# A change to a kernel

A Trainium2 kernel in Tile. Each change is traced through the code before it is run; then its result is given, and at the end why.

## The reference

~~~python
import numpy as np
import jax
import jax.numpy as jnp
def _softmax(x, axis=-1):
    return jax.nn.softmax(x, axis=axis)
def _gelu(x):
    return jax.nn.gelu(x, approximate=True)
def _silu(x):
    return jax.nn.silu(x)
def _sigmoid(x):
    return jax.nn.sigmoid(x)
def _layernorm(x, axis=-1, eps=1e-05):
    m = jnp.mean(x, axis=axis, keepdims=True)
    v = jnp.var(x, axis=axis, keepdims=True)
    return (x - m) / jnp.sqrt(v + eps)
def _scatter_add(tgt, idx, src, axis=0):
    return tgt.at[idx].add(src)
def _segment_sum(src, seg, n):
    return jax.ops.segment_sum(src, seg, n)
kernel_name = 'mk_flamingo_gated_d1_seqx_r8_866368'
def setup_inputs(seed: int=0):
    np.random.seed(seed)
    _w = jnp.asarray
    def _rec_inputs():
        import jax
        import jax.numpy as jnp
        _rk = jax.random.key(seed)
        x = -0.0002928 + 1 * jax.random.normal(jax.random.fold_in(_rk, 1), (8, 256, 128), jnp.float32)
        _lenS = 256 - jax.random.randint(jax.random.fold_in(_rk, 7), (8,), 0, max(1, 256 // 4) + 1, jnp.int32)
        _lenS2 = 1601 - jax.random.randint(jax.random.fold_in(_rk, 8), (8,), 0, max(1, 1601 // 4) + 1, jnp.int32)
        _ctx_1024P = jax.random.normal(jax.random.fold_in(_rk, 11), (8, 16, 128), jnp.float32)
        _ctx_1024c = jax.random.dirichlet(jax.random.fold_in(_rk, 511), 0.3 * jnp.ones((16,), jnp.float32), (8, 1601))
        _ctx_1024t = jnp.einsum('bsk,bkd->bsd', _ctx_1024c, _ctx_1024P)
        _ctx_1024t = _ctx_1024t * jax.lax.rsqrt(jnp.mean(jnp.square(_ctx_1024t)) + 1e-12) * 0.953939
        ctx_1024 = -1.39393e-06 + 0.999914 * (_ctx_1024t + 0.3 * jax.random.normal(jax.random.fold_in(_rk, 611), (8, 1601, 128), jnp.float32))
        _validS = jnp.arange(256)[None, :] < _lenS[:, None]
        _validS2 = jnp.arange(1601)[None, :] < _lenS2[:, None]
        _causal = jnp.tril(jnp.ones((256, 256), dtype=bool))
        mask_BxS2_bf0 = jnp.logical_not(jnp.ones((8, 1601), dtype=bool))
        _g = jax.random.normal(jax.random.fold_in(_rk, 9001), (2, 1), jnp.float32)
        _g = jnp.sign(_g) * jnp.maximum(jnp.abs(_g), 1.0) + (_g == 0) * 1.0
        g_xattn = _g[0]
        g_ffn = _g[1]
        return (x, ctx_1024, mask_BxS2_bf0, g_xattn, g_ffn)
    x, ctx_1024, mask_BxS2_bf0, g_xattn, g_ffn = _rec_inputs()
    def _L0_xattn_setup():
        import jax, jax.numpy as jnp
        import numpy as np
        B, S, D = (2, 256, 128)
        H, DK, DV = (16, 64, 64)
        NEG_INF = -1e+30
        key = jax.random.key(seed)
        ks = jax.random.split(key, 12)
        s = 0.02
        return {'queries': jax.random.normal(ks[0], (B, S, D), jnp.float32), 'keys': jax.random.normal(ks[1], (B, S, D), jnp.float32), 'values': jax.random.normal(ks[2], (B, S, D), jnp.float32), 'mask': jnp.zeros((B, S), dtype=bool), 'Wq': jax.random.normal(ks[3], (D, H * DK), jnp.float32) * s, 'bq': jnp.zeros((H * DK,), jnp.float32), 'Wk': jax.random.normal(ks[4], (D, H * DK), jnp.float32) * s, 'bk': jnp.zeros((H * DK,), jnp.float32), 'Wv': jax.random.normal(ks[5], (D, H * DV), jnp.float32) * s, 'bv': jnp.zeros((H * DV,), jnp.float32), 'Wo': jax.random.normal(ks[6], (H * DV, D), jnp.float32) * s, 'bo': jnp.zeros((D,), jnp.float32)}
    _L0_xattn_all = _L0_xattn_setup()
    _L0_xattn_in = {k: v for k, v in _L0_xattn_all.items() if k in ('Wq', 'bq', 'Wk', 'bk', 'Wv', 'bv', 'Wo', 'bo')}
    del _L0_xattn_all
    def _L0_ffn_setup():
        import jax, jax.numpy as jnp
        import numpy as np
        E, D, H = (8, 128, 512)
        B, S = (4, 512)
        TEMPERATURE = 1.0
        key = jax.random.key(seed)
        ks = jax.random.split(key, 7)
        sc = 0.02
        return {'x': jax.random.normal(ks[0], (B, S, D), dtype=jnp.float32), 'W1': jax.random.normal(ks[1], (E, D, H), dtype=jnp.float32) * sc, 'b1': jax.random.normal(ks[2], (E, H), dtype=jnp.float32) * sc, 'W2': jax.random.normal(ks[3], (E, H, D), dtype=jnp.float32) * sc, 'b2': jax.random.normal(ks[4], (E, D), dtype=jnp.float32) * sc, 'Wr': jax.random.normal(ks[5], (D, E), dtype=jnp.float32) * sc, 'br': jax.random.normal(ks[6], (E,), dtype=jnp.float32) * sc}
    _L0_ffn_all = _L0_ffn_setup()
    _L0_ffn_in = {k: v for k, v in _L0_ffn_all.items() if k in ('W1', 'b1', 'W2', 'b2', 'Wr', 'br')}
    del _L0_ffn_all
    return {'x': x, 'ctx_1024': ctx_1024, 'mask_BxS2_bf0': mask_BxS2_bf0, 'g_xattn': g_xattn, 'g_ffn': g_ffn, 'L0_xattn_Wq': _L0_xattn_in['Wq'], 'L0_xattn_bq': _L0_xattn_in['bq'], 'L0_xattn_Wk': _L0_xattn_in['Wk'], 'L0_xattn_bk': _L0_xattn_in['bk'], 'L0_xattn_Wv': _L0_xattn_in['Wv'], 'L0_xattn_bv': _L0_xattn_in['bv'], 'L0_xattn_Wo': _L0_xattn_in['Wo'], 'L0_xattn_bo': _L0_xattn_in['bo'], 'L0_ffn_W1': _L0_ffn_in['W1'], 'L0_ffn_b1': _L0_ffn_in['b1'], 'L0_ffn_W2': _L0_ffn_in['W2'], 'L0_ffn_b2': _L0_ffn_in['b2'], 'L0_ffn_Wr': _L0_ffn_in['Wr'], 'L0_ffn_br': _L0_ffn_in['br']}
def reference(x, ctx_1024, mask_BxS2_bf0, g_xattn, g_ffn, L0_xattn_Wq, L0_xattn_bq, L0_xattn_Wk, L0_xattn_bk, L0_xattn_Wv, L0_xattn_bv, L0_xattn_Wo, L0_xattn_bo, L0_ffn_W1, L0_ffn_b1, L0_ffn_W2, L0_ffn_b2, L0_ffn_Wr, L0_ffn_br):
    import jax
    import jax.numpy as jnp
    def _L0_xattn_ref(queries, keys, values, mask, Wq, bq, Wk, bk, Wv, bv, Wo, bo):
        import jax, jax.numpy as jnp
        import numpy as np
        B, S, D = (2, 256, 128)
        H, DK, DV = (16, 64, 64)
        NEG_INF = -1e+30
        b, sq, _ = queries.shape
        sk = keys.shape[1]
        q = (queries @ Wq + bq).reshape(b, sq, H, DK).transpose(0, 2, 1, 3)
        k = (keys @ Wk + bk).reshape(b, sk, H, DK).transpose(0, 2, 1, 3)
        v = (values @ Wv + bv).reshape(b, sk, H, DV).transpose(0, 2, 1, 3)
        scores = jnp.einsum('bhqd,bhkd->bhqk', q, k) / jnp.sqrt(jnp.float32(DK))
        scores = jnp.where(mask[:, None, None, :], NEG_INF, scores)
        causal = jnp.triu(jnp.ones((sq, sk), dtype=bool), k=1)
        scores = jnp.where(causal[None, None], NEG_INF, scores)
        attn = jax.nn.softmax(scores, axis=-1)
        out = jnp.einsum('bhqk,bhkd->bhqd', attn, v)
        out = out.transpose(0, 2, 1, 3).reshape(b, sq, H * DV)
        return out @ Wo + bo
    def _L0_ffn_ref(x, W1, b1, W2, b2, Wr, br):
        import jax, jax.numpy as jnp
        import numpy as np
        E, D, H = (8, 128, 512)
        B, S = (4, 512)
        TEMPERATURE = 1.0
        routing_logits = (x @ Wr + br) / TEMPERATURE
        routing_probs = jax.nn.softmax(routing_logits, axis=-1)
        indices = jnp.argmax(routing_probs, axis=-1)
        out = jnp.zeros_like(x)
        num_experts = W1.shape[0]
        for i in range(num_experts):
            mask = (indices == i).astype(x.dtype)[..., None]
            xi = x * mask
            h = jax.nn.relu(xi @ W1[i] + b1[i])
            out = out + (h @ W2[i] + b2[i])
        return out
    x = x + jnp.tanh(g_xattn[0]) * _L0_xattn_ref(_layernorm(x, axis=-1), ctx_1024, ctx_1024, mask_BxS2_bf0, L0_xattn_Wq, L0_xattn_bq, L0_xattn_Wk, L0_xattn_bk, L0_xattn_Wv, L0_xattn_bv, L0_xattn_Wo, L0_xattn_bo)
    x = x + jnp.tanh(g_ffn[0]) * _L0_ffn_ref(_layernorm(x, axis=-1), L0_ffn_W1, L0_ffn_b1, L0_ffn_W2, L0_ffn_b2, L0_ffn_Wr, L0_ffn_br)
    return x
_drawn_inputs = setup_inputs
def setup_inputs(seed=0):
    import zlib
    import numpy as np
    out = dict(_drawn_inputs(seed))
    spreads = {'L0_xattn_bq': (0.0, 0.8),
     'L0_xattn_bk': (0.0, 0.8),
     'L0_xattn_bv': (0.0, 0.1),
     'L0_xattn_bo': (0.0, 0.1)}
    factors = {'L0_xattn_Wq': 8.0, 'L0_xattn_Wk': 8.0, 'L0_ffn_b1': 3.915, 'L0_ffn_br': 2.689}
    for name, (base, spread) in spreads.items():
        noise = np.random.default_rng([zlib.crc32(name.encode()), seed]).standard_normal(out[name].shape)
        drawn = base * np.exp(spread * noise) if base else spread * noise
        out[name] = jnp.asarray(drawn.astype(out[name].dtype))
    for name, factor in factors.items():
        out[name] = (out[name] * factor).astype(out[name].dtype)
    return out
~~~

## The kernel

This version passes the check below.

~~~python
from contextlib import ExitStack
import concourse.bass as bass
import concourse.tile as tile
from concourse import mybir
from concourse.masks import make_identity
from concourse._compat import with_exitstack
F32 = mybir.dt.float32
BF16 = mybir.dt.bfloat16
U8 = mybir.dt.uint8
I32 = mybir.dt.int32
AF = mybir.ActivationFunctionType
ALU = mybir.AluOpType
AX = mybir.AxisListType
PSUM = bass.MemoryType.PSUM
P = 128
B, S, D = 8, 256, 128
SK = 1601
H, DK = 16, 64
E, FF = 8, 512
NPAIR = B // 2
NC = H // 2
NHC = FF // P
EPS = 1e-5
NEG = -1e30
NEG_ALL = -1e29
N = B * S
NT = N // P
NDYN = NT - 1
ROW = 264
WROW = 1156
AT_C, AT_B1 = FF, FF + D
U0, K0, K1, U1, SW = 1, 2, 130, 386, 387
@with_exitstack
def tile_gated_xattn_moe(
    ctx: ExitStack,
    tc: tile.TileContext,
    x, cx, mask, g_x, g_f, wq, bq, wk, bk, wv, bv, wo, bo, w1, b1, w2, b2, wr, br, out,
):
    nc = tc.nc
    const = ctx.enter_context(tc.tile_pool(name="const", bufs=1))
    p1 = ctx.enter_context(tc.tile_pool(name="p1", bufs=1))
    p2 = ctx.enter_context(tc.tile_pool(name="p2", bufs=2))
    p4 = ctx.enter_context(tc.tile_pool(name="p4", bufs=4))
    p5 = ctx.enter_context(tc.tile_pool(name="p5", bufs=5))
    ps_s = ctx.enter_context(tc.tile_pool(name="ps_s", bufs=2, space=PSUM))
    ps_t = ctx.enter_context(tc.tile_pool(name="ps_t", bufs=2, space=PSUM))
    ps_m = ctx.enter_context(tc.tile_pool(name="ps_m", bufs=2, space=PSUM))
    dram = ctx.enter_context(tc.tile_pool(name="dram", bufs=1, space=bass.MemoryType.DRAM))
    def misc(name):
        return ps_m.tile([P, 512], F32, tag="misc", name=name)
    def free_order(ins, key):
        tc.declare_no_dep(ins.ins, group=key, reason="rows of their own")
        tc.add_to_no_dep_group(key, ins.ins)
    x_sb = [const.tile([P, 4, D], F32, name=f"x_{p}") for p in range(NPAIR)]
    c_sb = [const.tile([P, 4, D], F32, name=f"c_{p}") for p in range(NPAIR)]
    def load_x(eng, p):
        eng.dma_start(
            out=x_sb[p].rearrange("p (b t) d -> p b t d", b=2),
            in_=x[2 * p : 2 * p + 2].rearrange("b (t p) d -> p b t d", p=P),
        )
    def load_c(eng, p):
        for b in range(2):
            eng.dma_start(
                out=c_sb[p][:, 2 * b : 2 * b + 2], in_=cx[2 * p + b, 0:S, :].rearrange("(t p) d -> p t d", p=P)
            )
    wq_sb = const.tile([P, H * DK], F32, name="wq_sb")
    wk_sb = const.tile([P, H * DK], F32, name="wk_sb")
    wv_sb = const.tile([P, H * DK], F32, name="wv_sb")
    wo_sb = const.tile([P, NC, D], F32, name="wo_sb")
    ws = const.tile([P, E, WROW], F32, name="ws")
    wr_sb = const.tile([P, E], F32, name="wr_sb")
    bo_sb = const.tile([P, D], F32, name="bo_sb")
    br4 = const.tile([1, 4 * E], F32, name="br4")
    g_sb = const.tile([P, 2], F32, name="g_sb")
    mask_sb = const.tile([P, B, S], U8, name="mask_sb")
    NB = 3 * NC + E * NHC
    brow = const.tile([NB, P], F32, name="brow")
    b2_sb = const.tile([E, D], F32, name="b2_sb")
    load_x(nc.sync, 0)
    load_c(nc.scalar, 0)
    for i, b_ in enumerate((bq, bk, bv)):
        nc.scalar.dma_start(out=brow[i * NC : (i + 1) * NC, :], in_=b_.rearrange("(c p) -> c p", p=P))
    nc.scalar.dma_start(out=brow[24:56, :], in_=b1.rearrange("e (c p) -> (e c) p", p=P))
    nc.sync.dma_start(out=wq_sb, in_=wq)
    nc.sync.dma_start(out=wk_sb, in_=wk)
    nc.sync.dma_start(out=mask_sb, in_=mask[:, 0:S].partition_broadcast(P))
    nc.sync.dma_start(out=wv_sb, in_=wv)
    rows = const.tile([P, NT, ROW], F32, name="rows")
    ident = const.tile([P, P], F32, name="ident")
    make_identity(nc, ident)
    mhalf = const.tile([P, 4], F32, name="mhalf")
    nc.vector.memset(mhalf, -0.5)
    warm = const.tile([P, 4], F32, name="warm")
    nc.scalar.activation(warm, mhalf, AF.Exp)
    ksum = rows[:, NT - B : NT, 0 : 2 * D]
    TAIL = SK % S
    def keys_at(lo):
        return cx[:, lo : lo + S, :].rearrange("b (p k) d -> p b (k d)", k=2)
    def add_keys(i):
        if i < SK // S - 1:
            nc.gpsimd.dma_start(out=ksum, in_=keys_at(i * S), accum_op=ALU.add)
        else:
            nc.gpsimd.dma_start(
                out=ksum[0:TAIL, :, 0:D], in_=cx[:, SK - TAIL : SK, :].rearrange("b p d -> p b d"), accum_op=ALU.add
            )
    load_x(nc.sync, 1)
    load_c(nc.sync, 1)
    nc.sync.dma_start(out=ksum, in_=keys_at(SK - TAIL - S))
    nc.sync.dma_start(out=wo_sb, in_=wo.rearrange("(c p) d -> p c d", p=P))
    nc.sync.dma_start(out=g_sb[:, 0:1], in_=g_x.partition_broadcast(P))
    nc.sync.dma_start(out=g_sb[:, 1:2], in_=g_f.partition_broadcast(P))
    for t in range(4):
        nc.sync.dma_start(out=br4[:, t * E : (t + 1) * E], in_=br.rearrange("(o e) -> o e", o=1))
    nc.sync.dma_start(out=bo_sb, in_=bo.partition_broadcast(P))
    nc.sync.dma_start(out=wr_sb, in_=wr)
    nc.sync.dma_start(out=b2_sb, in_=b2)
    for p in range(2, NPAIR):
        load_x(nc.sync, p)
        load_c(nc.sync, p)
    nc.sync.dma_start(out=ws[:, :, 0:FF], in_=w1.rearrange("e d f -> d e f"))
    for e in range(E):
        nc.sync.dma_start(
            out=ws[:, e, FF : 2 * FF].rearrange("p (c d) -> p c d", d=D),
            in_=w2[e].rearrange("(c p) d -> p c d", p=P),
        )
    causal = const.tile([P, SW], F32, name="causal")
    nc.gpsimd.memset(causal, 0.0)
    for at in (K0, K1 + P):
        nc.gpsimd.affine_select(
            out=causal[:, at : at + P],
            in_=causal[:, at : at + P],
            compare_op=ALU.is_ge,
            fill=NEG,
            base=0,
            pattern=[[-1, P]],
            channel_multiplier=1,
        )
    ident_bf = const.tile([P, P], BF16, name="ident_bf")
    bT = const.tile([P, NB], F32, name="bT")
    bqT = const.tile([P, NC], F32, name="bqT")
    rb1 = const.tile([P, E * NHC], F32, name="rb1")
    tg = const.tile([P, 2], F32, name="tg")
    bias = const.tile([P, B, SW], BF16, name="bias")
    def bias_vectors():
        bt_ps = misc("bt_ps")
        nc.tensor.transpose(bt_ps[:, 0:NB], brow, ident[0:NB, 0:NB])
        nc.vector.tensor_copy(bT, bt_ps[:, 0:NB])
        nc.vector.tensor_scalar(bqT, bT[:, 0:NC], 0.125, None, ALU.mult)
    def plain_constants():
        nc.vector.memset(ones, 1.0)
        for e in range(E):
            nc.vector.memset(rank[:, e : e + 1], float(E - e))
        nc.vector.memset(ones_bf, 1.0)
        nc.vector.memset(upto, 0.0)
        for e in range(E):
            nc.vector.memset(upto[:, e, 0 : e + 1], 1.0)
        nc.vector.memset(rows[:, :, 2 * D + 1 : ROW], 0.0)
        nc.vector.tensor_copy(ident_bf, ident)
        nc.vector.memset(bias[:, :, 0:1], 0.0)
        nc.vector.memset(bias[:, :, U0 : U0 + 1], NEG_ALL)
        nc.vector.memset(bias[:, :, U1 : U1 + 1], NEG_ALL)
    def mask_bias(p):
        for at, n in ((K0, P), (K1, S)):
            nc.vector.scalar_tensor_tensor(
                out=bias[:, 2 * p : 2 * p + 2, at : at + n],
                in0=mask_sb[:, 2 * p : 2 * p + 2, 0:n],
                scalar=NEG,
                in1=causal[:, at : at + n].unsqueeze(1).to_broadcast([P, 2, n]),
                op0=ALU.mult,
                op1=ALU.add,
            )
    def gates():
        nc.scalar.activation(tg, g_sb, AF.Tanh)
    def scaled_bo():
        nc.vector.tensor_scalar(bo_sb, bo_sb, tg[:, 0:1], None, ALU.mult)
    def more_constants():
        nc.vector.tensor_copy(
            ws[:, :, FF + AT_B1 : FF + AT_B1 + NHC],
            bT[:, 3 * NC : 3 * NC + E * NHC].rearrange("p (e c) -> p e c", c=NHC),
        )
        nc.vector.tensor_scalar(rb1, bT[:, 3 * NC : 3 * NC + E * NHC], 0.0, None, ALU.max)
    ones = const.tile([P, P], F32, name="ones")
    rank = const.tile([P, E], F32, name="rank")
    ones_bf = const.tile([P, P], BF16, name="ones_bf")
    before = const.tile([P, P], BF16, name="before")
    def counted(name, shape, pattern, base=0, mult=0):
        i = const.tile([P, *shape], I32, name=f"{name}_i")
        f = const.tile([P, *shape], F32, name=name)
        made.append((i, f, pattern, base, mult))
        return i, f
    made = []
    _, lane = counted("lane", [1], [[0, 1]], 0, 1)
    _, first = counted("first", [E], [[N, E]])
    _, fills = counted("fills", [E, NDYN], [[0, E], [P, NDYN]], P)
    _, num_i = counted("num_i", [NDYN, E], [[1, NDYN], [0, E]])
    _, num_e = counted("num_e", [NDYN, E], [[0, NDYN], [1, E]])
    token_i, _ = counted("token", [NT], [[P, NT]], 0, 1)
    upto = const.tile([P, E, E], F32, name="upto")
    to_i = const.tile([P, E + NDYN], I32, name="to_i")
    blank = const.tile([P, 2 * ROW], F32, name="blank")
    def routing_constants():
        nc.gpsimd.memset(blank, 0.0)
        nc.gpsimd.memset(before, 1.0)
        nc.gpsimd.affine_select(
            out=before, in_=before, compare_op=ALU.is_gt, fill=0.0, base=0, pattern=[[1, P]], channel_multiplier=-1
        )
        for i, f, pattern, base, mult in made:
            nc.gpsimd.iota(i, pattern=pattern, base=base, channel_multiplier=mult)
            nc.vector.tensor_copy(f, i)
        nc.vector.tensor_copy(rows[:, :, 2 * D : 2 * D + 1].bitcast(I32), token_i.unsqueeze(2))
        nc.gpsimd.memset(to_i, 2 * N)
    cb = [const.tile([P, E], F32, name=f"cb_{p}") for p in range(NPAIR)]
    store = dram.tile([E * N, ROW], F32, name="store")
    out_rows = out.rearrange("b s d -> (b s) d")
    by_part = store.rearrange("(p g r) c -> p g (r c)", p=P, r=2)
    NFILL = 16
    def fill(i):
        n = E * N // (2 * P) // NFILL
        nc.sync.dma_start(out=by_part[:, n * i : n * (i + 1)], in_=blank.unsqueeze(1).to_broadcast([P, n, 2 * ROW]))
    def other(e):
        part = ws[:, e, FF + AT_C : FF + AT_C + D]
        pr = p1.tile([P, NHC, D], F32, tag="rest", name=f"pr_{e}")
        w = ws[:, e, FF : 2 * FF].rearrange("p (c d) -> p c d", d=D)
        r = rb1[:, e * NHC : (e + 1) * NHC].unsqueeze(2).to_broadcast([P, NHC, D])
        nc.gpsimd.tensor_tensor(pr, w, r, ALU.mult)
        nc.gpsimd.tensor_tensor(pr[:, 0:2], pr[:, 0:2], pr[:, 2:4], ALU.add)
        nc.gpsimd.tensor_tensor(part, pr[:, 0], pr[:, 1], ALU.add)
    def others():
        part = ws[:, :, FF + AT_C : FF + AT_C + D]
        zero = p1.tile([P, E, D], F32, tag="rest", name="zero")
        for h in range(2):
            ps = misc(f"zero_{h}")
            nc.tensor.matmul(ps, lhsT=ones, rhs=part[:, 4 * h : 4 * h + 4], start=True, stop=True)
            nc.vector.tensor_copy(zero[:, 4 * h : 4 * h + 4].rearrange("p e d -> p (e d)"), ps)
        yield
        all_ps = misc("all_ps")
        nc.tensor.matmul(all_ps[:, 0:D], lhsT=ones[0:E, :], rhs=b2_sb, start=True, stop=True)
        total = const.tile([P, D], F32, name="total")
        nc.vector.tensor_reduce(total, zero.rearrange("p e d -> p d e"), AX.X, ALU.add)
        nc.vector.tensor_tensor(total, all_ps[:, 0:D], total, ALU.add)
        yield
        for e in range(0, E, 2):
            z = zero[:, e : e + 2]
            nc.gpsimd.tensor_tensor(z, total.unsqueeze(1).to_broadcast([P, 2, D]), z, ALU.subtract)
            nc.gpsimd.tensor_scalar(part[:, e : e + 2], z, tg[:, 1:2], None, ALU.mult)
            yield
    z0 = const.tile([B, D], F32, name="z0")
    z_rows = dram.tile([B, D], F32, name="z_rows")
    zb = const.tile([P, B, D], F32, name="zb")
    def mean_value():
        cm_ps = misc("cm_ps")
        for b in range(B):
            for k in range(2):
                nc.tensor.matmul(
                    cm_ps[:, b : b + 1], lhsT=ksum[:, b, k * D : (k + 1) * D], rhs=ones[:, 0:1],
                    start=(k == 0), stop=(k == 1),
                )
        cm = const.tile([P, B], F32, name="cm")
        nc.vector.tensor_scalar(cm, cm_ps[:, 0:B], 1.0 / SK, None, ALU.mult)
        yield
        vm_ps = misc("vm_ps")
        for c in range(NC):
            nc.tensor.matmul(
                vm_ps[:, c * B : (c + 1) * B], lhsT=wv_sb[:, c * P : (c + 1) * P], rhs=cm, start=True, stop=True
            )
        vm = const.tile([P, NC, B], F32, name="vm")
        nc.vector.tensor_copy(vm.rearrange("p c b -> p (c b)"), vm_ps[:, 0 : NC * B])
        yield
        z_ps = misc("z_ps")
        for c in range(NC):
            nc.tensor.matmul(z_ps[0:B, 0:D], lhsT=vm[:, c], rhs=wo_sb[:, c], start=(c == 0), stop=(c == NC - 1))
        nc.vector.tensor_scalar(z0, z_ps[0:B, 0:D], tg[0:B, 0:1], None, ALU.mult)
        nc.sync.dma_start(out=z_rows, in_=z0)
        nc.sync.dma_start(out=zb, in_=z_rows.partition_broadcast(P))
        yield
    ln = {}
    def ln_stats(key, src, t):
        if t == 0:
            st = p2.tile([P, 4, 6], F32, tag="ln_st", name=f"st_{key}")
            mv = p2.tile([P, 4, 2], F32, tag="ln_mv", name=f"mv_{key}")
            ln[key] = st, mv
        st, mv = ln[key][:2]
        nc.vector.bn_stats(st[:, t], src[:, t])
        nc.vector.bn_aggr(mv[:, t], st[:, t])
        if t == 3:
            ve = p2.tile([P, 4], F32, tag="ln_ve", name=f"ve_{key}")
            nc.gpsimd.tensor_scalar(ve, mv[:, :, 1], EPS, None, ALU.add)
            rstd = p2.tile([P, 4], F32, tag="ln_rs", name=f"rs_{key}")
            nc.gpsimd.tensor_tensor(rstd, ve, mhalf, ALU.pow)
            shift = p2.tile([P, 4], F32, tag="ln_sh", name=f"sh_{key}")
            nc.gpsimd.tensor_scalar(shift, mv[:, :, 0], -1.0, None, ALU.mult)
            nc.gpsimd.tensor_tensor(shift, shift, rstd, ALU.mult)
            ln[key] = shift, rstd
    def ln_apply(key, dst, src):
        shift, rstd = ln.pop(key)
        for t in range(4):
            nc.scalar.activation(
                dst[:, t], src[:, t], AF.Identity, bias=shift[:, t : t + 1], scale=rstd[:, t : t + 1]
            )
    def transposed(dst, src, name):
        ps = misc(f"tr_{name}")
        for t in range(4):
            nc.tensor.transpose(ps[:, t * P : (t + 1) * P], src[:, t], ident)
        nc.vector.tensor_copy(dst, ps)
    xT, cT, qT, kT, vS, attT, umask = {}, {}, {}, {}, {}, {}, {}
    xn = {}
    def prologue_c(p):
        cT[p] = p2.tile([P, 512], F32, tag="cT", name=f"cT_{p}")
        transposed(cT[p], c_sb[p], f"c{p}")
    def prologue_apply(p):
        xn[p] = p1.tile([P, 4, D], F32, tag="xn", name=f"xn_{p}")
        ln_apply(f"x{p}", xn[p], x_sb[p])
    def prologue_x(p):
        xT[p] = p2.tile([P, 512], F32, tag="xT", name=f"xT_{p}")
        transposed(xT[p], xn.pop(p), f"x{p}")
    def add_bo(p):
        nc.gpsimd.tensor_tensor(x_sb[p], x_sb[p], bo_sb.unsqueeze(1).to_broadcast([P, 4, D]), ALU.add)
    NG = NC * NPAIR
    def query(g):
        p, c = g // NC, g % NC
        ps = misc(f"q_{g}")
        nc.tensor.matmul(ps, lhsT=wq_sb[:, c * P : (c + 1) * P], rhs=xT[p], start=True, stop=True)
        qT[g] = p2.tile([P, 512], F32, tag="qT", name=f"qT_{g}")
        nc.scalar.activation(qT[g], ps, AF.Identity, bias=bqT[:, c : c + 1], scale=0.125)
    def key(g):
        p, c = g // NC, g % NC
        ps = misc(f"k_{g}")
        nc.tensor.matmul(ps, lhsT=wk_sb[:, c * P : (c + 1) * P], rhs=cT[p], start=True, stop=True)
        kT[g] = p2.tile([P, 512], F32, tag="kT", name=f"kT_{g}")
        nc.scalar.activation(kT[g], ps, AF.Identity, bias=bT[:, NC + c : NC + c + 1])
    def value(n):
        h, t = n // 4, n % 4
        if t == 0:
            vS[h] = p2.tile([P, 4, 512], F32, tag="v", name=f"v_{h}")
        p, c = h // 2, 4 * (h % 2)
        ps = misc(f"v_{n}")
        nc.tensor.matmul(
            ps, lhsT=cT[p][:, t * P : (t + 1) * P], rhs=wv_sb[:, c * P : c * P + 512], start=True, stop=True
        )
        nc.scalar.activation(vS[h][:, t], ps, AF.Identity)
    sc, prob, nmax, ssum, probT = {}, {}, {}, {}, {}
    def biases(g):
        for b in range(2):
            sc[g, b] = ps_s.tile([P, 2, 512], F32, tag="sc", name=f"sc_{g}_{b}")
            for j in range(2):
                nc.tensor.matmul(
                    sc[g, b][:, j, 0:SW], lhsT=ident_bf, rhs=bias[:, 2 * (g // NC) + b], start=True, stop=False
                )
    def scores(g, b):
        q, k, s = qT[g], kT[g], sc[g, b]
        for at, n, t in ((K0, P, 0), (K1, S, 1)):
            for j in range(2):
                r = slice(DK * j, DK * (j + 1))
                nc.tensor.matmul(
                    s[:, j, at : at + n],
                    lhsT=q[r, b * S + t * P : b * S + (t + 1) * P],
                    rhs=k[r, b * S : b * S + n],
                    start=False,
                    stop=(t == 1),
                )
        nmax[g, b] = p4.tile([P, 2, 2], F32, tag="nmax", name=f"nmax_{g}_{b}")
        for t, (lo, hi) in enumerate(((U0, K1), (K1, SW))):
            nc.vector.tensor_reduce(nmax[g, b][:, t], s[:, :, lo:hi], AX.X, ALU.max, negate=True)
    def exps(g, b):
        s, m = sc.pop((g, b)), nmax.pop((g, b))
        pr = p5.tile([P, 2, SW], F32, tag="prob", name=f"prob_{g}_{b}")
        sm = p4.tile([P, 2, 2], F32, tag="ssum", name=f"ssum_{g}_{b}")
        for t, (lo, hi) in enumerate(((U0, K1), (K1, SW))):
            for j in range(2):
                nc.scalar.activation(
                    pr[:, j, lo:hi],
                    s[:, j, lo:hi],
                    AF.Exp,
                    bias=m[:, t, j : j + 1],
                    accum_out=sm[:, t, j : j + 1],
                )
        prob[g, b], ssum[g, b] = pr, sm
    def normalized(g, b):
        pr = prob[g, b]
        rs = p4.tile([P, 2, 2], F32, tag="rs", name=f"rs_{g}_{b}")
        nc.vector.reciprocal(rs, ssum.pop((g, b)))
        if g % NC == 0:
            p = g // NC
            if b == 0:
                umask[p] = p2.tile([P, 4], F32, tag="um", name=f"um_{p}")
            nc.gpsimd.tensor_copy(umask[p][:, 2 * b : 2 * b + 1], pr[:, 0, U0 : U0 + 1])
            nc.gpsimd.tensor_copy(umask[p][:, 2 * b + 1 : 2 * b + 2], pr[:, 0, U1 : U1 + 1])
        for t, (lo, hi) in enumerate(((K0, K1), (K1, U1))):
            r = rs[:, t].unsqueeze(2).to_broadcast([P, 2, hi - lo])
            nc.gpsimd.tensor_tensor(pr[:, :, lo:hi], pr[:, :, lo:hi], r, ALU.mult)
    def turn(g, i):
        b, j = i // 2, i % 2
        pr = prob[g, b]
        ps = ps_t.tile([P, 512], F32, tag="pt", name=f"pt_{g}_{i}")
        for n in range(3):
            nc.tensor.transpose(ps[:, n * P : (n + 1) * P], pr[:, j, K0 + n * P : K0 + (n + 1) * P], ident)
        pt = p5.tile([P, 3 * P], F32, tag="probT", name=f"probT_{g}_{i}")
        nc.vector.tensor_copy(pt, ps[:, 0 : 3 * P])
        probT[g, i] = pt
        if j == 1:
            prob.pop((g, b))
    def values(g):
        p, c = g // NC, g % NC
        o = misc(f"o_{g}")
        v = vS[g // 4]
        for b in range(2):
            for n in range(2):
                for j in range(2):
                    cols = slice((c % 4) * P + DK * j, (c % 4) * P + DK * (j + 1))
                    lo = b * S + n * P
                    nc.tensor.matmul(
                        o[DK * j : DK * (j + 1), lo : (b + 1) * S],
                        lhsT=v[:, 2 * b + n, cols],
                        rhs=probT[g, 2 * b + j][:, 0:S] if n == 0 else probT[g, 2 * b + j][:, S : S + P],
                        start=(n == 0),
                        stop=(n == 1),
                    )
        for i in range(4):
            probT.pop((g, i))
        attT[g] = p1.tile([P, 512], F32, tag="attT", name=f"attT_{g}", bufs=NC + 4)
        nc.vector.tensor_scalar(attT[g], o, bT[:, 2 * NC + c : 2 * NC + c + 1], None, ALU.add)
    x2T = {}
    def residual(p):
        z = p1.tile([P, 4, D], F32, tag="rest", name=f"z_{p}")
        for b in range(2):
            nc.gpsimd.tensor_tensor(
                z[:, 2 * b : 2 * b + 2],
                zb[:, 2 * p + b : 2 * p + b + 1].to_broadcast([P, 2, D]),
                umask[p][:, 2 * b : 2 * b + 2].unsqueeze(2).to_broadcast([P, 2, D]),
                ALU.mult,
            )
        nc.gpsimd.tensor_tensor(x_sb[p], x_sb[p], z, ALU.add)
    y_ps = {}
    def attention_out(p, t):
        ps = y_ps[p, t] = misc(f"y_{p}_{t}")
        for c in range(NC):
            nc.tensor.matmul(
                ps[:, 0:D],
                lhsT=attT[p * NC + c][:, t * P : (t + 1) * P],
                rhs=wo_sb[:, c],
                start=(c == 0),
                stop=(c == NC - 1),
            )
    def evict_out(p, t):
        ps = y_ps.pop((p, t))
        nc.vector.scalar_tensor_tensor(
            rows[:, 4 * p + t, D : 2 * D], ps[:, 0:D], tg[:, 0:1], x_sb[p][:, t], ALU.mult, ALU.add
        )
    def norm2_stats(p, t):
        ln_stats(f"y{p}", rows[:, 4 * p : 4 * p + 4, D : 2 * D], t)
    def norm2_apply(p):
        ln_apply(f"y{p}", rows[:, 4 * p : 4 * p + 4, 0:D], rows[:, 4 * p : 4 * p + 4, D : 2 * D])
    def norm2_turn(p):
        x2T[p] = p2.tile([P, 512], F32, tag="x2T", name=f"x2T_{p}")
        transposed(x2T[p], rows[:, 4 * p : 4 * p + 4, 0:D], f"y{p}")
    hot_of = {}
    def router(p):
        ps = misc(f"lg_{p}")
        lg, eq = [ps[:, k * 4 * E : (k + 1) * 4 * E].rearrange("p (t e) -> p t e", e=E) for k in range(2)]
        nc.tensor.matmul(ps[:, 0 : 4 * E], lhsT=ones[0:1, :], rhs=br4[0:1], start=True, stop=False)
        for t in range(4):
            nc.tensor.matmul(
                lg[:, t], lhsT=x2T[p][:, t * P : (t + 1) * P], rhs=wr_sb, start=False, stop=(t == 3)
            )
        best = p2.tile([P, 2, 4], F32, tag="best", name=f"best_{p}")
        nc.vector.tensor_reduce(best[:, 0], lg, AX.X, ALU.max)
        nc.vector.tensor_tensor(eq, lg, best[:, 0].unsqueeze(2).to_broadcast([P, 4, E]), ALU.is_equal)
        nc.vector.tensor_tensor(eq, eq, rank.unsqueeze(1).to_broadcast([P, 4, E]), ALU.mult)
        nc.vector.tensor_reduce(best[:, 1], eq, AX.X, ALU.max)
        hot = hot_of[p] = p2.tile([P, 4, E], BF16, tag="hot", name=f"hot_{p}")
        nc.vector.tensor_tensor(hot, eq, best[:, 1].unsqueeze(2).to_broadcast([P, 4, E]), ALU.is_equal)
    def router_places(p):
        hot = hot_of[p]
        n_ps = misc(f"n_{p}")
        for t in range(4):
            at = n_ps[:, t * E : (t + 1) * E]
            nc.tensor.matmul(at, lhsT=before, rhs=hot[:, t], start=True, stop=(t == 0))
            for u in range(t):
                nc.tensor.matmul(at, lhsT=ones_bf, rhs=hot[:, u], start=False, stop=(u == t - 1))
        for u in range(4):
            nc.tensor.matmul(n_ps[:, 4 * E : 5 * E], lhsT=ones_bf, rhs=hot[:, u], start=(u == 0), stop=(u == 3))
        start = first if p == 0 else cb[p - 1]
        at = n_ps[:, 0 : 4 * E].rearrange("p (t e) -> p t e", e=E)
        nc.vector.tensor_tensor(at, at, start.unsqueeze(1).to_broadcast([P, 4, E]), ALU.add)
        nc.vector.tensor_tensor(cb[p], n_ps[:, 4 * E : 5 * E], start, ALU.add)
        nc.vector.tensor_tensor(at, at, hot, ALU.mult)
        places[p] = const.tile([P, 4], I32, name=f"posi_{p}")
        pos = n_ps[:, 5 * E : 5 * E + 4]
        nc.vector.tensor_reduce(pos, at, AX.X, ALU.add)
        nc.vector.tensor_copy(places[p], pos)
    places = {}
    def scatter(n):
        p, t = n // 4, n % 4
        ins = nc.gpsimd.indirect_dma_start(
            out=store,
            out_offset=bass.IndirectOffsetOnAxis(ap=places[p][:, t : t + 1], axis=0),
            in_=rows[:, n],
            in_offset=None,
            bounds_check=E * N - 1,
            oob_is_err=True,
        )
        free_order(ins, "store")
    valid, chunk_of, expert_of = {}, {}, {}
    def plan():
        n = const.tile([P, E], F32, name="n_of")
        nc.vector.tensor_tensor(n, cb[NPAIR - 1], first, ALU.subtract)
        ok = const.tile([P, E + NDYN], F32, name="ok")
        nc.vector.tensor_tensor(ok[:, 0:E], n, lane.to_broadcast([P, E]), ALU.is_gt)
        big = const.tile([P, E, NDYN], F32, name="big")
        nc.vector.tensor_tensor(big, n.unsqueeze(2).to_broadcast([P, E, NDYN]), fills, ALU.is_gt)
        m = const.tile([P, E], F32, name="m_of")
        nc.vector.tensor_reduce(m, big, AX.X, ALU.add)
        tri = const.tile([P, E, E], F32, name="tri")
        nc.vector.tensor_tensor(tri, upto, m.unsqueeze(1).to_broadcast([P, E, E]), ALU.mult)
        end = const.tile([P, E], F32, name="end_of")
        nc.vector.tensor_reduce(end, tri, AX.X, ALU.add)
        wide = const.tile([P, NDYN, E], F32, name="wide")
        nc.vector.tensor_tensor(wide, end.unsqueeze(1).to_broadcast([P, NDYN, E]), num_i, ALU.is_le)
        whose = const.tile([P, NDYN], F32, name="whose")
        nc.vector.tensor_reduce(whose, wide, AX.X, ALU.add)
        nc.vector.tensor_scalar(whose, whose, float(E - 1), None, ALU.min)
        nc.vector.tensor_tensor(wide, num_e, whose.unsqueeze(2).to_broadcast([P, NDYN, E]), ALU.is_equal)
        nc.vector.tensor_tensor(m, m, end, ALU.subtract)
        both = const.tile([P, NDYN, E], F32, name="both")
        nc.vector.tensor_tensor(both, wide, m.unsqueeze(1).to_broadcast([P, NDYN, E]), ALU.mult)
        k = const.tile([P, NDYN], F32, name="k_of")
        nc.vector.tensor_reduce(k, both, AX.X, ALU.add)
        nc.vector.scalar_tensor_tensor(k, k, 1.0, num_i[:, :, 0], ALU.add, ALU.add)
        nc.vector.tensor_tensor(wide, wide, n.unsqueeze(1).to_broadcast([P, NDYN, E]), ALU.mult)
        left = const.tile([P, NDYN], F32, name="left")
        nc.vector.tensor_reduce(left, wide, AX.X, ALU.add)
        nc.vector.scalar_tensor_tensor(left, k, -float(P), left, ALU.mult, ALU.add)
        nc.vector.tensor_tensor(ok[:, E:], left, lane.to_broadcast([P, NDYN]), ALU.is_gt)
        ok_i = const.tile([P, E + NDYN], I32, name="ok_i")
        nc.vector.tensor_copy(ok_i, ok)
        nc.vector.scalar_tensor_tensor(k, whose, float(NT), k, ALU.mult, ALU.add)
        to_load = const.tile([P, 2, NDYN], I32, name="to_load")
        nc.vector.tensor_copy(to_load[:, 0], k)
        nc.vector.tensor_copy(to_load[:, 1], whose)
        valid[0] = ok_i
        chunk_of[0] = to_load
    chunks = store.rearrange("(c p) r -> c p r", p=P)
    loaded, weights, xsT, hT = {}, {}, {}, {}
    NCH, AHEAD = E + NDYN, 5
    def fetch(i):
        r = p5.tile([P, ROW], F32, tag="probT", name=f"sorted_{i}")
        if i < E:
            nc.sync.dma_start(out=r, in_=chunks[i * NT])
            weights[i] = ws[:, i, 0:FF], ws[:, i, FF:WROW]
        else:
            j = i - E
            e = nc.sync.value_load(chunk_of[0][0:1, 1, j : j + 1], min_val=0, max_val=E - 1)
            w = p1.tile([P, FF], F32, tag="attT", name=f"wa_{i}", bufs=NC + 4)
            v = p5.tile([P, WROW - FF], F32, tag="prob", name=f"wb_{i}")
            nc.sync.dma_start(out=w, in_=ws[:, bass.ds(e, 1), 0:FF].rearrange("p o r -> p (o r)"))
            nc.sync.dma_start(out=v, in_=ws[:, bass.ds(e, 1), FF:WROW].rearrange("p o r -> p (o r)"))
            weights[i] = w, v
            c = nc.sync.value_load(chunk_of[0][0:1, 0, j : j + 1], min_val=0, max_val=E * NT - 1)
            nc.sync.dma_start(out=r, in_=chunks[bass.ds(c, 1)].rearrange("o p r -> (o p) r"))
        loaded[i] = r
    def first_layer(i):
        r, (w, v) = loaded[i], weights[i]
        nc.vector.copy_predicated(to_i[:, i : i + 1], valid[0][:, i : i + 1], r[:, 2 * D : 2 * D + 1].bitcast(I32))
        ps = misc(f"xs_{i}")
        nc.tensor.transpose(ps[:, 0:P], r[:, 0:D], ident)
        xsT = p2.tile([P, P], F32, tag="kT", name=f"xsT_{i}")
        nc.vector.tensor_copy(xsT, ps[:, 0:P])
        h_ps = ps_s.tile([P, 512], F32, tag="sc", name=f"hs_{i}")
        for c in range(NHC):
            nc.tensor.matmul(
                h_ps[:, c * P : (c + 1) * P], lhsT=w[:, c * P : (c + 1) * P], rhs=xsT, start=True, stop=True
            )
        h = p2.tile([P, NHC, P], F32, tag="qT", name=f"h_{i}")
        for c in range(NHC):
            nc.scalar.activation(
                h[:, c], h_ps[:, c * P : (c + 1) * P], AF.Relu, bias=v[:, AT_B1 + c : AT_B1 + c + 1]
            )
        hT[i] = h
        nc.gpsimd.tensor_tensor(r[:, D : 2 * D], r[:, D : 2 * D], v[:, AT_C : AT_C + D], ALU.add)
    def second_layer(i):
        r, (_, w), h = loaded.pop(i), weights.pop(i), hT.pop(i)
        ps = ps_t.tile([P, 512], F32, tag="pt", name=f"ys_{i}")
        for c in range(NHC):
            nc.tensor.matmul(
                ps[:, 0:D],
                lhsT=h[:, c],
                rhs=w[:, c * D : (c + 1) * D],
                start=(c == 0),
                stop=(c == NHC - 1),
            )
        o = p4.tile([P, D], F32, tag="o", name=f"o_{i}")
        nc.vector.scalar_tensor_tensor(o, ps[:, 0:D], tg[:, 1:2], r[:, D : 2 * D], ALU.mult, ALU.add)
        ins = nc.gpsimd.indirect_dma_start(
            out=out_rows,
            out_offset=bass.IndirectOffsetOnAxis(ap=to_i[:, i : i + 1], axis=0),
            in_=o,
            in_offset=None,
            bounds_check=N - 1,
            oob_is_err=False,
        )
        free_order(ins, "out")
    def experts():
        plan()
        for i in range(AHEAD):
            fetch(i)
        for i in range(NCH + 1):
            if i + AHEAD < NCH:
                fetch(i + AHEAD)
            if i < NCH:
                first_layer(i)
            if i >= 1:
                second_layer(i - 1)
    def beside_copies(p, c):
        f, n = p - 1, p + 1
        if n < NPAIR and c < 4:
            ln_stats(f"x{n}", x_sb[n], c)
    def beside_scores(p, c):
        f, n = p - 1, p + 1
        if f >= 0:
            if 2 <= c <= 5:
                attention_out(f, c - 2)
            if 3 <= c <= 5:
                norm2_stats(f, c - 3)
            if c == 7:
                norm2_turn(f)
        if n < NPAIR:
            if c == 3:
                prologue_c(n)
            if c == 5:
                prologue_x(n)
        if f >= 0:
            if 2 <= c <= 5:
                evict_out(f, c - 2)
            if c == 5:
                norm2_stats(f, 3)
        if f >= 1 and c == 0:
            router(f - 1)
        if f >= 1 and c == 1:
            router_places(f - 1)
    def beside_values(p, c):
        if p + 1 < NPAIR and c == 4:
            prologue_apply(p + 1)
        if p >= 1 and c == 6:
            norm2_apply(p - 1)
    with tc.manual_schedule():
        plain_constants()
        for t in range(4):
            ln_stats("x0", x_sb[0], t)
        bias_vectors()
        prologue_c(0)
        prologue_apply(0)
        prologue_x(0)
        query(0)
        key(0)
        mask_bias(0)
        value(0)
        value(1)
        routing_constants()
        more_constants()
        for p in range(1, NPAIR):
            mask_bias(p)
        mean, rest_of = mean_value(), others()
        for g in range(NG + 2):
            p, c = g // NC, g % NC
            old, new = g - 2 if g >= 2 else None, g + 1 if g + 1 < NG else None
            if g == 1:
                gates()
            if NC <= g < NC + NFILL:
                fill(g - NC)
            if p >= 1 and c == 2:
                residual(p - 1)
            if old is not None:
                turn(old, 0)
            if new is not None:
                query(new)
            if g == NC + 1:
                next(mean)
            if old is not None:
                turn(old, 1)
            if 1 <= g <= NG:
                exps(g - 1, 1)
            beside_copies(p, c)
            if new is not None:
                key(new)
            if old is not None:
                turn(old, 2)
            if 1 <= g <= NG:
                for b in range(2):
                    normalized(g - 1, b)
            if g + 2 < NG:
                value(g + 2)
            if g == NC + 1:
                next(mean)
            beside_values(p, c)
            if old is not None:
                turn(old, 3)
            if g == 2:
                scaled_bo()
            beside_scores(p, c)
            if g < NG:
                biases(g)
                scores(g, 0)
                exps(g, 0)
                scores(g, 1)
            if g == NC:
                next(mean)
            if old is not None:
                values(old)
            if g < SK // S:
                add_keys(g)
            if NC + 4 <= g < NC + 4 + E:
                other(g - NC - 4)
            if NC + 4 + E <= g < NC + 10 + E:
                next(rest_of)
            if p < NPAIR and c == 3:
                add_bo(p)
            if NG - 8 <= g < NG:
                scatter(g - (NG - 8))
            if g == NG:
                residual(NPAIR - 1)
    p = NPAIR - 1
    for t in range(4):
        attention_out(p, t)
        evict_out(p, t)
        norm2_stats(p, t)
    norm2_apply(p)
    norm2_turn(p)
    router(p)
    router_places(p)
    for n in range(8, NT):
        scatter(n)
    experts()
_INS = [
    "x", "ctx_1024", "mask_BxS2_bf0", "g_xattn", "g_ffn",
    "L0_xattn_Wq", "L0_xattn_bq", "L0_xattn_Wk", "L0_xattn_bk", "L0_xattn_Wv", "L0_xattn_bv",
    "L0_xattn_Wo", "L0_xattn_bo",
    "L0_ffn_W1", "L0_ffn_b1", "L0_ffn_W2", "L0_ffn_b2", "L0_ffn_Wr", "L0_ffn_br",
]
_OUTS = [((B, S, D), "float32")]
def kernel(**inputs):
    import numpy as _np
    import concourse.bacc as _bacc
    import concourse.tile as _tile
    from concourse import mybir as _mybir
    from concourse.bass_utils import run_bass_kernel_spmd as _run
    nc = _bacc.Bacc("TRN2", target_bir_lowering=False, num_devices=1)
    arrays, args = {}, []
    for name in _INS:
        a = _np.ascontiguousarray(inputs[name])
        arrays[f"in_{name}_dram"] = a
        args.append(nc.dram_tensor(f"in_{name}_dram", a.shape, _mybir.dt.from_np(a.dtype), kind="ExternalInput").ap())
    for i, (shape, dtype) in enumerate(_OUTS):
        dt = _mybir.dt.from_np(_np.dtype(dtype))
        args.append(nc.dram_tensor(f"out_{i}_dram", shape, dt, kind="ExternalOutput").ap())
    with _tile.TileContext(nc) as tc:
        tile_gated_xattn_moe(tc, *args)
    r = _run(nc, [arrays], core_ids=[0])
    got = tuple(r.results[0][f"out_{i}_dram"] for i in range(len(_OUTS)))
    return got[0]
~~~

## The check

Each version is built for the chip and then run in the instruction-level simulator with its race detector on. The run must end, and the outputs must be finite and agree with the reference within bounds. A version can fail by a data race, a semaphore race, a deadlock, NaN or inf, wrong values, a read of memory that it has not written, or a refusal by the build. The simulator fills memory that was never written with NaN and refuses most reads of bytes that still belong to an earlier tile. Tile gives a tile its slot at its first write; tiles of one tag take their slots in the order in which the code first writes them, while other ready work may be reordered; a deadlock over slots is found when the kernel is built. The race detector takes semaphore waits and drains, with what follows from them, as order. Queue order serves between TensorE's matmuls and transposes, except in the row-tile case below; on another engine it does not order a compute instruction's write after an earlier compute instruction's read, whatever the distance. It also counts as data races, when nothing orders them, two engines on one PSUM bank and 32-partition quadrant, reads included; two matmuls from different row tiles of one tiling mode into one bank and quadrant; and two Pool instructions in which different Q7 cores both read or both write the same 16 partitions, the cores being counted from each operand's start partition. A wait on an engine's compute instruction covers its earlier compute instructions. Most reads of SBUF or PSUM bytes last written under another tensor's name are refused, padding included.

## Change 1, to the kernel above

~~~diff
--- before.py
+++ after.py
@@ -189,17 +189,18 @@
         made.append((i, f, pattern, base, mult))
         return i, f
     made = []
-    _, lane = counted("lane", [1], [[0, 1]], 0, 1)
     _, first = counted("first", [E], [[N, E]])
     _, fills = counted("fills", [E, NDYN], [[0, E], [P, NDYN]], P)
     _, num_i = counted("num_i", [NDYN, E], [[1, NDYN], [0, E]])
     _, num_e = counted("num_e", [NDYN, E], [[0, NDYN], [1, E]])
     token_i, _ = counted("token", [NT], [[P, NT]], 0, 1)
     upto = const.tile([P, E, E], F32, name="upto")
-    to_i = const.tile([P, E + NDYN], I32, name="to_i")
     blank = const.tile([P, 2 * ROW], F32, name="blank")
     def routing_constants():
         nc.gpsimd.memset(blank, 0.0)
+        for r in range(2):
+            at = r * ROW + 2 * D
+            nc.gpsimd.memset(blank[:, at : at + 1].bitcast(I32), 2 * N)
         nc.gpsimd.memset(before, 1.0)
         nc.gpsimd.affine_select(
             out=before, in_=before, compare_op=ALU.is_gt, fill=0.0, base=0, pattern=[[1, P]], channel_multiplier=-1
@@ -208,7 +209,6 @@
             nc.gpsimd.iota(i, pattern=pattern, base=base, channel_multiplier=mult)
             nc.vector.tensor_copy(f, i)
         nc.vector.tensor_copy(rows[:, :, 2 * D : 2 * D + 1].bitcast(I32), token_i.unsqueeze(2))
-        nc.gpsimd.memset(to_i, 2 * N)
     cb = [const.tile([P, E], F32, name=f"cb_{p}") for p in range(NPAIR)]
     store = dram.tile([E * N, ROW], F32, name="store")
     out_rows = out.rearrange("b s d -> (b s) d")
@@ -315,6 +315,8 @@
         transposed(xT[p], xn.pop(p), f"x{p}")
     def add_bo(p):
         nc.gpsimd.tensor_tensor(x_sb[p], x_sb[p], bo_sb.unsqueeze(1).to_broadcast([P, 4, D]), ALU.add)
+    NATT = NC + 4
+    att = const.tile([P, NATT * 512], F32, name="att")
     NG = NC * NPAIR
     def query(g):
         p, c = g // NC, g % NC
@@ -417,7 +419,7 @@
                     )
         for i in range(4):
             probT.pop((g, i))
-        attT[g] = p1.tile([P, 512], F32, tag="attT", name=f"attT_{g}", bufs=NC + 4)
+        attT[g] = att[:, g % NATT * 512 : (g % NATT + 1) * 512]
         nc.vector.tensor_scalar(attT[g], o, bT[:, 2 * NC + c : 2 * NC + c + 1], None, ALU.add)
     x2T = {}
     def residual(p):
@@ -500,12 +502,13 @@
             oob_is_err=True,
         )
         free_order(ins, "store")
-    valid, chunk_of, expert_of = {}, {}, {}
+    chunk_of = {}
+    later = dram.tile([E, P, WROW], F32, name="later")
+    def keep_weights():
+        nc.sync.dma_start(out=later.rearrange("e p r -> p e r"), in_=ws)
     def plan():
         n = const.tile([P, E], F32, name="n_of")
         nc.vector.tensor_tensor(n, cb[NPAIR - 1], first, ALU.subtract)
-        ok = const.tile([P, E + NDYN], F32, name="ok")
-        nc.vector.tensor_tensor(ok[:, 0:E], n, lane.to_broadcast([P, E]), ALU.is_gt)
         big = const.tile([P, E, NDYN], F32, name="big")
         nc.vector.tensor_tensor(big, n.unsqueeze(2).to_broadcast([P, E, NDYN]), fills, ALU.is_gt)
         m = const.tile([P, E], F32, name="m_of")
@@ -521,46 +524,32 @@
         nc.vector.tensor_scalar(whose, whose, float(E - 1), None, ALU.min)
         nc.vector.tensor_tensor(wide, num_e, whose.unsqueeze(2).to_broadcast([P, NDYN, E]), ALU.is_equal)
         nc.vector.tensor_tensor(m, m, end, ALU.subtract)
-        both = const.tile([P, NDYN, E], F32, name="both")
-        nc.vector.tensor_tensor(both, wide, m.unsqueeze(1).to_broadcast([P, NDYN, E]), ALU.mult)
+        nc.vector.tensor_tensor(wide, wide, m.unsqueeze(1).to_broadcast([P, NDYN, E]), ALU.mult)
         k = const.tile([P, NDYN], F32, name="k_of")
-        nc.vector.tensor_reduce(k, both, AX.X, ALU.add)
+        nc.vector.tensor_reduce(k, wide, AX.X, ALU.add)
         nc.vector.scalar_tensor_tensor(k, k, 1.0, num_i[:, :, 0], ALU.add, ALU.add)
-        nc.vector.tensor_tensor(wide, wide, n.unsqueeze(1).to_broadcast([P, NDYN, E]), ALU.mult)
-        left = const.tile([P, NDYN], F32, name="left")
-        nc.vector.tensor_reduce(left, wide, AX.X, ALU.add)
-        nc.vector.scalar_tensor_tensor(left, k, -float(P), left, ALU.mult, ALU.add)
-        nc.vector.tensor_tensor(ok[:, E:], left, lane.to_broadcast([P, NDYN]), ALU.is_gt)
-        ok_i = const.tile([P, E + NDYN], I32, name="ok_i")
-        nc.vector.tensor_copy(ok_i, ok)
         nc.vector.scalar_tensor_tensor(k, whose, float(NT), k, ALU.mult, ALU.add)
-        to_load = const.tile([P, 2, NDYN], I32, name="to_load")
-        nc.vector.tensor_copy(to_load[:, 0], k)
-        nc.vector.tensor_copy(to_load[:, 1], whose)
-        valid[0] = ok_i
+        to_load = const.tile([P, NDYN], I32, name="to_load")
+        nc.vector.tensor_copy(to_load, k)
         chunk_of[0] = to_load
     chunks = store.rearrange("(c p) r -> c p r", p=P)
     loaded, weights, xsT, hT = {}, {}, {}, {}
-    NCH, AHEAD = E + NDYN, 5
+    NCH, NW = E + NDYN, NATT * 512 // WROW
     def fetch(i):
-        r = p5.tile([P, ROW], F32, tag="probT", name=f"sorted_{i}")
+        r = loaded[i] = rows[:, i % NT]
         if i < E:
             nc.sync.dma_start(out=r, in_=chunks[i * NT])
-            weights[i] = ws[:, i, 0:FF], ws[:, i, FF:WROW]
+            w = ws[:, i]
         else:
             j = i - E
-            e = nc.sync.value_load(chunk_of[0][0:1, 1, j : j + 1], min_val=0, max_val=E - 1)
-            w = p1.tile([P, FF], F32, tag="attT", name=f"wa_{i}", bufs=NC + 4)
-            v = p5.tile([P, WROW - FF], F32, tag="prob", name=f"wb_{i}")
-            nc.sync.dma_start(out=w, in_=ws[:, bass.ds(e, 1), 0:FF].rearrange("p o r -> p (o r)"))
-            nc.sync.dma_start(out=v, in_=ws[:, bass.ds(e, 1), FF:WROW].rearrange("p o r -> p (o r)"))
-            weights[i] = w, v
-            c = nc.sync.value_load(chunk_of[0][0:1, 0, j : j + 1], min_val=0, max_val=E * NT - 1)
+            c = nc.sync.value_load(chunk_of[0][0:1, j : j + 1], min_val=0, max_val=E * NT - 1)
             nc.sync.dma_start(out=r, in_=chunks[bass.ds(c, 1)].rearrange("o p r -> (o p) r"))
-        loaded[i] = r
+            at = j % NW * WROW
+            w = att[:, at : at + WROW]
+            nc.sync.dma_start(out=w, in_=later[bass.ds(c // NT, 1)].rearrange("o p r -> (o p) r"))
+        weights[i] = w[:, 0:FF], w[:, FF:WROW]
     def first_layer(i):
         r, (w, v) = loaded[i], weights[i]
-        nc.vector.copy_predicated(to_i[:, i : i + 1], valid[0][:, i : i + 1], r[:, 2 * D : 2 * D + 1].bitcast(I32))
         ps = misc(f"xs_{i}")
         nc.tensor.transpose(ps[:, 0:P], r[:, 0:D], ident)
         xsT = p2.tile([P, P], F32, tag="kT", name=f"xsT_{i}")
@@ -592,7 +581,7 @@
         nc.vector.scalar_tensor_tensor(o, ps[:, 0:D], tg[:, 1:2], r[:, D : 2 * D], ALU.mult, ALU.add)
         ins = nc.gpsimd.indirect_dma_start(
             out=out_rows,
-            out_offset=bass.IndirectOffsetOnAxis(ap=to_i[:, i : i + 1], axis=0),
+            out_offset=bass.IndirectOffsetOnAxis(ap=r[:, 2 * D : 2 * D + 1].bitcast(I32), axis=0),
             in_=o,
             in_offset=None,
             bounds_check=N - 1,
@@ -601,15 +590,15 @@
         free_order(ins, "out")
     def experts():
         plan()
-        for i in range(AHEAD):
+        for i in range(E + NW):
             fetch(i)
         for i in range(NCH + 1):
-            if i + AHEAD < NCH:
-                fetch(i + AHEAD)
             if i < NCH:
                 first_layer(i)
             if i >= 1:
                 second_layer(i - 1)
+            if E <= i - 1 and i - 1 + NW < NCH:
+                fetch(i - 1 + NW)
     def beside_copies(p, c):
         f, n = p - 1, p + 1
         if n < NPAIR and c < 4:
@@ -712,6 +701,8 @@
                 other(g - NC - 4)
             if NC + 4 + E <= g < NC + 10 + E:
                 next(rest_of)
+            if g == NC + 11 + E:
+                keep_weights()
             if p < NPAIR and c == 3:
                 add_bo(p)
             if NG - 8 <= g < NG:
~~~

### Trace

1. Hunks in order.
 - `lane` and `to_i` go. `blank` gets an int32 `2 * N` in column `2 * D` of each of its two rows.
 - The Pool `memset(to_i, 2 * N)` goes.
 - `att`, a const tile [128, 6144] F32, replaces tag `attT` (12 slots of [128, 512]). `attT[g]` is a slice of it.
 - A DRAM tile `later` [8, 128, 1156] appears, with `keep_weights` copying `ws` into it.
 - `plan` loses `ok`, `both`, `left` and `ok_i`; `to_load` shrinks to [128, 15].
 - `fetch` loads into `rows[:, i % NT]` and into `att[:, at : at + WROW]`, without tags.
 - `first_layer` loses `copy_predicated`; `second_layer` takes its offsets from `r[:, 2 * D : 2 * D + 1]`.
 - The fetch-ahead scheme changes; `keep_weights()` runs at g = NC+11+E = 27.

2. `blank`. ROW = 264 and 2*D = 256, so the int columns are 256 and 520 of 528. `memset(blank, 0.0)` precedes both on Pool, with the same partitions and hence the same cores. An I32 memset of 2*N is what `to_i` took before. As fp32 bits 4096 is a tiny finite number, and the fill is a plain DMA copy, so the bits survive. The fills: n = 16384/256/16 = 4 and 16 fills give 64 = all g of `by_part`. They run at g = 8..23, the first scatter at g = 24, and the `store` tile carries that dependency; `free_order` only frees scatters from each other.

3. Does the fill value replace the removed validity test? A real row's column 256 holds its token (`token_i`). Expert e's rows occupy e*2048 .. e*2048+n-1 without holes, so every other row of `store` keeps 4096. The out scatter has `bounds_check=N - 1, oob_is_err=False`, so 4096 > 2047 is skipped, as the old `to_i` default was. An expert with n = 0 loads a blank chunk 0 and writes nothing.

4. Dynamic chunks. `fills` is 128, 256, ..., so m = ceil(n/128)-1 for n > 0. For j inside expert e, k = m-end+1+j runs 1..m. For an unused j, `whose` is clamped to 7 and k = m7-end7+1+j > m7: blank rows. For an unused j the largest k is at j = 14: m7-end7+15 <= 15, so the chunk is at most 7*16+15 = 127, within `max_val`. `c // NT` gives exactly `whose`, because k <= 15. The in-place `wide * m` destroys the one-hot, but its later readers (`n`, `left`) are gone. `k` is reduced after that product, as before.

5. `c // NT` on the loaded register: a value 0..127 gives 0..7, inside E = 8. Whether the expression lowering takes a floor division is not printed. Nothing printed refuses it, and register expressions are the ordinary form.

6. `att` during attention. Slot g % 12. Values of G are written at g = G+2. For G = 12 (slot 0, holder 0) the write is at g = 14; pair 0's readers `attention_out(0, t)` are issued at g = 10..13. Middle: G = 20, write at 22, pair 1's reads end at 21. Last overlap: G = 28, write at 30, pair 2's reads end at 29. So no holder is overwritten early in program order, and Tile turns the remaining WAR into waits. Pair 3 (G = 24..31) sits in slots 0..7 and is read after the loop, before any fetch.

7. `att` as a weight store. NW = 6144 // 1156 = 5, ending at 5780 <= 6144. First trips: fetches 0..12 are issued up front, j = 0..4 taking slots 0..4. They write after `attention_out(3, t)` in program order, so each gets a WAR wait. At i = 9, after `second_layer(8)`, fetch(13) has j = 5, slot 0, whose user i = 8 is finished in program order. Middle: i = 12 fetches 16, j = 8, slot 3, user 11 just done. Last: i = 18 fetches 22, j = 14, slot 4, user 17 done. `first_layer(13)` comes at i = 13, four trips after its fetch. All 23 chunks are fetched.

8. `rows` as landing space. fetch(0..15) overwrite columns whose readers and writers include `scatter(n)`, the turns, norm and evictions, all earlier in program order. The loads read `store`, hence also wait for the scatters. fetch(16) at i = 12 reuses column 0, whose `second_layer(0)` was at i = 1. Could it overwrite the offset column while the out DMA still reads it? The offset AP is an operand of the indirect DMA, as `places[p][:, t : t + 1]` is, and fetch is not in group "out", so the WAR stands. The Pool add in `first_layer` writes 128..255 only, so column 256 is intact. The RAW from load to offset read is by the same tile.

9. Offset operand legality: [128, 1] int32 by `bitcast(I32)`, one column of a wider tile, the same form as `to_i[:, i : i + 1]`.

10. `later`. Are all 1156 columns of `ws` written by g = 27? W1 0..511, W2 512..1023, `part` 1024..1151, b1 1152..1155 by `more_constants`. `other` runs at g = 12..19; `others` yields 1+1+4 = 6 times and `next(rest_of)` runs at g = 20..25. So `part` holds its final value two trips earlier. The DMA has 128*8 runs of 4624 bytes, far under 65,535 descriptors per engine. Every later fetch reads bytes written under `later`. The Trainium skill's DMA page says queues do not order a dependent DMA; a completion wait does, and Tile emits it for the RAW on the DRAM tile.

11. Deadlock? `keep_weights` on SP waits for Pool results of g = 25, which need no later SP DMA. The fetch tags are gone, so there are fewer slot waits; `o`, `kT`, `qT`, `sc` and `pt` still rotate in code order. `plan` precedes the first `value_load`.

12. Space: `att` is 24,576 bytes, as 12*2,048 was; the removed tiles shrink the total. Tags `prob` (774 floats) and `probT` (384) keep their maxima, set by attention tiles. No PSUM tile changes.

13. Remaining names: `lane`, `valid`, `AHEAD` and `to_i` have no reader left. `ws[:, i]` gives [128, 1156], split at FF as before; `v[:, AT_B1 + c]` lands on 640..643 of 644.

14. Weighing: no fault found. The riskiest new access is the reuse of `rows` and `att` by untagged fetches; it closes on `fetch(i - 1 + NW)` following `second_layer(i - 1)`, plus Tile's WAR waits. The residue is the unprinted lowering of `c // NT`. The forecast is a pass.

Verdict before the run: it passes the check (chance of passing: 82 in 100).

### Result

The version passed the check. It also gave the right result on a Trainium2 chip.

## Why change 1 passed

A near version gave wrong values:

~~~text
output 0 (8, 256, 128): relative error 4.211e-02 (under 2e-2 is asked for); farthest at (5, 156, 41): -0.7084212899208069 for -0.2650207281112671
~~~

From that version to this one:

~~~diff
--- before.py
+++ after.py
@@ -316,5 +316,5 @@
     def add_bo(p):
         nc.gpsimd.tensor_tensor(x_sb[p], x_sb[p], bo_sb.unsqueeze(1).to_broadcast([P, 4, D]), ALU.add)
-    NATT = NC + 1
+    NATT = NC + 4
     att = const.tile([P, NATT * 512], F32, name="att")
     NG = NC * NPAIR
@@ -535,5 +535,5 @@
     chunks = store.rearrange("(c p) r -> c p r", p=P)
     loaded, weights, xsT, hT = {}, {}, {}, {}
-    NCH, AHEAD = E + NDYN, 8
+    NCH, NW = E + NDYN, NATT * 512 // WROW
     def fetch(i):
         r = loaded[i] = rows[:, i % NT]
@@ -545,6 +545,6 @@
             c = nc.sync.value_load(chunk_of[0][0:1, j : j + 1], min_val=0, max_val=E * NT - 1)
             nc.sync.dma_start(out=r, in_=chunks[bass.ds(c, 1)].rearrange("o p r -> (o p) r"))
-            at = j % (NATT * 512 // WROW) * WROW
-            w = p1.tile([P, WROW], F32, tag='wtest', name=f'wt_{i}', bufs=1)
+            at = j % NW * WROW
+            w = att[:, at : at + WROW]
             nc.sync.dma_start(out=w, in_=later[bass.ds(c // NT, 1)].rearrange("o p r -> (o p) r"))
         weights[i] = w[:, 0:FF], w[:, FF:WROW]
@@ -591,13 +591,13 @@
     def experts():
         plan()
-        for i in range(AHEAD):
+        for i in range(E + NW):
             fetch(i)
         for i in range(NCH + 1):
-            if i + AHEAD < NCH:
-                fetch(i + AHEAD)
             if i < NCH:
                 first_layer(i)
             if i >= 1:
                 second_layer(i - 1)
+            if E <= i - 1 and i - 1 + NW < NCH:
+                fetch(i - 1 + NW)
     def beside_copies(p, c):
         f, n = p - 1, p + 1
~~~

`att` is one const tile cut into slices, so nothing rotates or holds a slot per head pair. A rewrite of a slice is ordered after the reads that precede it in the code, but a read that follows it gets the new bytes. Tile tracks these dependencies through the accesses to the tile, in code order. Ring depth `NATT = NC + 4` = 12 must therefore suffice by itself.

`values(G)` writes slot `G % NATT` at trip G+2; pair f, for f below 3, is read by `attention_out(f, t)` at trips 8(f+1)+2+t, before `values(old)` in the same trip. With 12 slots pair 2's holder G=16 is overwritten by G=28 at trip 30, after its last read at trip 29.

With `NATT = NC + 1` = 9, G=25 takes the slot of G=16 at trip 27 and G=26 that of G=17 at trip 28. The reads t=2 (trip 28) and t=3 (trip 29) then mix pair 3's head values into pair 2. Only t=2 and t=3, the odd batch of a pair, are hit. The message's farthest point, (5, 156), is batch 5, the odd one of pair 2, at t=3. Values stay finite and accesses ordered, so neither a race nor NaN appears. In the kernel before the change, `tag="attT"` with `bufs=NC + 4` gave every `attT[g]` its own tile.

The trace in hindsight. The forecast was right. Step 6 decided it: it set the write trip G+2 against the read trips for G=12, G=20 and G=28, which is exactly the count that fails with nine slots. Recounted, those trips hold, as do the five weight slots ending at 5780, the 64 fill groups and the last fetch of 22 at i=18. Step 5 left the lowering of `c // NT` open; the pass, and the right result on the chip, settle it. Step 14 named the fetches as the riskiest access, while the near version broke at the attention slices of step 6.

To carry over. When per-item tiles of a rotating tag become hand-indexed slices of one tile, count for the first, a middle and the last group that each slice's rewrite comes after the old holder's last read in program order, since Tile orders the accesses but no longer keeps the old contents.
